# A change to a kernel

A Trainium2 kernel in raw Bass. Each change is traced through the code before it is run; then its result is given, and at the end why.

## The inputs

From the reference program:

~~~python
kernel_name = 'mk_gnn_resnorm_d4_gnn_r32_b4bd69'
~~~

The reference program's inputs, by name, type and shape:

~~~text
x: float32 [50000, 128]
src: int32 [50000]
dst: int32 [50000]
edge_attr_128: float32 [50000, 128]
edge_weight1: float32 [50000, 1]
L0_gnn_W: float32 [128, 128]
L0_gnn_b: float32 [128]
L0_gnn_ln_gamma: float32 [128]
L0_gnn_ln_beta: float32 [128]
L1_gnn_ln_in_g: float32 [128]
L1_gnn_ln_in_b: float32 [128]
L1_gnn_Wq: float32 [3, 128, 256]
L1_gnn_bq: float32 [3, 256]
L1_gnn_Wk: float32 [3, 128, 256]
L1_gnn_bk: float32 [3, 256]
L1_gnn_Wv: float32 [3, 128, 256]
L1_gnn_bv: float32 [3, 256]
L1_gnn_We: float32 [3, 1, 256]
L1_gnn_Wskip: float32 [3, 128, 128]
L1_gnn_bskip: float32 [3, 128]
L1_gnn_ln_g: float32 [3, 128]
L1_gnn_ln_b: float32 [3, 128]
L2_gnn_adj_norm_sp: float32 [1]
L2_gnn_W_l: float32 [128, 128]
L2_gnn_b_l: float32 [128]
L2_gnn_W_r: float32 [128, 128]
L2_gnn_gamma: float32 [128]
L2_gnn_beta: float32 [128]
L3_gnn_Wq: float32 [128, 128]
L3_gnn_bq: float32 [128]
L3_gnn_Wk: float32 [128, 128]
L3_gnn_bk: float32 [128]
L3_gnn_Wv: float32 [128, 128]
L3_gnn_bv: float32 [128]
L3_gnn_We: float32 [128, 128]
L3_gnn_Wskip: float32 [128, 128]
L3_gnn_bskip: float32 [128]
L3_gnn_Wbeta: float32 [384, 1]
L3_gnn_ln_gamma: float32 [128]
L3_gnn_ln_beta: float32 [128]
~~~

## The kernel

This version passes the check below. Parts that the changes do not touch are left out, as marked.

~~~python
from contextlib import ExitStack
import concourse.bass as bass
import concourse.mybir as mybir
import numpy as np
F32 = mybir.dt.float32
BF16 = mybir.dt.bfloat16
F16 = mybir.dt.float16
I32 = mybir.dt.int32
ALU = mybir.AluOpType
ACT = mybir.ActivationFunctionType
AX = mybir.AxisListType
P = 128
D = 128
J = 7
U = 4
SCORE, SHARE = 2, 1
EAHEAD = 5
JN = 7
UB = 8
RING = 4
# ... lines 21 to 38 left out
def wait(eng, sem, value, passed=None):
    if isinstance(value, int) and value <= 0:
        return
    eng.wait_ge(sem, value)
    if passed is not None and not isinstance(value, int):
        eng.sem_inc(passed, 1)
class Chain:
    def __init__(self, eng, sem, per=0):
        self.eng, self.sem, self.per, self.base, self.n = eng, sem, per, 0, 0
# ... lines 48 to 84 left out
class Chunk:
# ... lines 86 to 88 left out
        self.there = not isinstance(t, int) or 0 <= self.n < k.NB
    def slot(self, ring):
        return self.u % ring
    def count(self, per, more):
        return self.n * per + more
    def use(self, ring):
        return self.t * (UB // ring) + self.u // ring
# ... lines 96 to 98 left out
    def __init__(self, eng, sem, passed, shared=False):
        self.passed = passed
        self.eng, self.sem, self.shared, self.per, self.chunk, self.n = eng, sem, shared, None, None, 0
# ... lines 102 to 146 left out
        self.count = sb(f"{name}_count", [P, 1])
# ... lines 148 to 222 left out
def setup(k):
    nc, A = k.nc, k.a
    NB, COLS, T = k.NB, k.COLS, k.T
    with ExitStack() as c:
        sb = lambda n, s, d=F32: c.enter_context(nc.sbuf_tensor(k.name(n), s, d))
        ps = lambda n: c.enter_context(nc.psum_tensor(k.name(n), [P, 512], F32))
        sem = lambda n: k.semaphore(n)
# ... lines 230 to 232 left out
        slot_i, slot, end, upto = cols("slot_i", I32), cols("slot"), cols("end"), cols("upto")
        a0, a1, count, before = cols("a0"), cols("a1"), cols("count"), cols("before")
# ... lines 235 to 246 left out
        any_end, small = sb("any_end", [P, 1]), sb("small", [P, 6])
# ... lines 248 to 258 left out
        rooting, rooted, passed = sem("rooting"), sem("rooted"), sem("passed")
        idx_in = [sem(f"idx_in{u}") for u in range(UB)]
        got_in = [sem(f"got_in{u}") for u in range(UB)]
# ... lines 262 to 268 left out
        with nc.Block() as b:
            @b.sync
            def _(sp):
# ... lines 272 to 277 left out
                def one(t, u):
                    ch = Chunk(k, t, u, EAHEAD)
                    if ch.there:
                        wait(sp, got_in[ch.slot(UB)], ch.use(UB) * 16 * J)
                        sp.dma_start(idx[:, ch.slot(UB), :], src[:, ch.n, :]).then_inc(idx_in[ch.slot(UB)], 16)
                    ch = Chunk(k, t, u)
                    if ch.there:
                        wait(sp, got_in[ch.slot(UB)], (ch.use(UB) + 1) * 16 * J)
# ... lines 286 to 296 left out
            def _(pool):
# ... lines 298 to 312 left out
                def one(t, u):
                    ch, i = Chunk(k, t, u), u % UB
                    wait(pool, idx_in[i], (ch.use(UB) + 1) * 16, passed)
                    wait(pool, put_out[i], ch.use(UB) * 16, passed)
                    for j in range(J):
                        pool.indirect_dma_start(got[:, i, j, :], None, A["x"],
                                                bass.IndirectOffsetOnAxis(ap=idx[:, i, j : j + 1], axis=0)).then_inc(got_in[i], 16)
                walk(k, pool, one, 0, 0)
            @b.scalar
            def _(act):
# ... lines 323 to 325 left out
                act.activation(guess[:], guess[:], ACT.Exp, scale=-0.5).then_inc(rooted, 1)
            @b.vector
            def _(dve):
# ... lines 329 to 366 left out
                step(dve.tensor_copy(small[:, 4:5], later[:, 0:1]))
                step(dve.tensor_copy(small[:, 5:6], before[:, COLS - 1 : COLS]))
# ... lines 369 to 375 left out
                step(dve.tensor_reduce(small[:, 0:1], k.join[:], AX.X, ALU.max))
                step(dve.tensor_tensor(small[:, 0:1], small[:, 0:1], any_end[:], ALU.mult))
                step(dve.tensor_tensor(small[:, 1:2], small[:, 0:1], first_slot[:], ALU.mult))
                step(dve.tensor_scalar(small[:, 2:3], small[:, 0:1], -FAR, FAR, ALU.mult, ALU.add))
                step(dve.tensor_tensor(small[:, 1:2], small[:, 1:2], small[:, 2:3], ALU.add))
                step(dve.tensor_copy(k.join_row[:], small[:, 1:2]))
                step(dve.tensor_copy(k.joined[:], small[:, 0:1]))
                step(dve.tensor_tensor(small[:, 1:2], small[:, 0:1], dst[:, 0:1], ALU.mult))
                step(dve.tensor_tensor(small[:, 1:2], small[:, 1:2], small[:, 2:3], ALU.add))
                step(dve.tensor_copy(k.head_out[:], small[:, 1:2]))
                step(dve.tensor_scalar(head[:], head[:], small[:, 0:1], None, ALU.mult))
                step(dve.tensor_scalar(rowt[:], upper[:], -FAR, FAR, ALU.mult, ALU.add))
                step(dve.tensor_tensor(rowt[:], rowt[:], row_ps[:, 2 * P : 3 * P], ALU.add))
                step(dve.tensor_reduce(small[:, 2:3], rowt[:], AX.X, ALU.min))
                step(dve.tensor_scalar(place[:], later[:], small[:, 2:3], None, ALU.min))
                step(dve.tensor_copy(field(rec, PLACE), col(place)))
                step(dve.scalar_tensor_tensor(rowt[:], row_ps[:, 3 * P : 4 * P], 1.0, lower[:], ALU.add, ALU.mult))
                step(dve.tensor_reduce(small[:, 2:3], rowt[:], AX.X, ALU.max))
                step(dve.tensor_scalar(small[:, 2:3], small[:, 2:3], -1.0, None, ALU.add))
                step(dve.memset(tmp[:, 0:1], -1.0))
                step(dve.tensor_copy(tmp[:, 1:COLS], before[:, 0 : COLS - 1]))
                step(dve.tensor_scalar(tmp[:], tmp[:], small[:, 2:3], None, ALU.max))
# ... lines 398 to 496 left out
            def _(pe):
# ... lines 498 to 501 left out
                pe.transpose(row_ps[:, 2 * P : 3 * P], wide(small[:, 4:5], P), k.ident[:])
                pe.transpose(row_ps[:, 3 * P : 4 * P], wide(small[:, 5:6], P), k.ident[:]).then_inc(told, 1)
# ... lines 504 to 530 left out
class LogNorm:
    SETS = 1
    def __init__(self, k, c, i):
# ... lines 534 to 542 left out
        self.passed = k.semaphore(f"passed{i}")
# ... lines 544 to 555 left out
    def log(self, act, c):
# ... lines 557 to 561 left out
        act.activation(flat(self.guess), flat(self.guess), ACT.Exp, scale=-0.5).then_inc(self.guessed, 1)
# ... lines 563 to 596 left out
class Norm:
    def __init__(self, k, c, i):
# ... lines 599 to 604 left out
        self.passed = k.semaphore(f"passed{i}")
# ... lines 606 to 629 left out
class Flow:
# ... lines 631 to 633 left out
        sem = lambda n: k.semaphore(n)
# ... lines 635 to 650 left out
        self.made, self.z_in, self.passed = sem("made"), sem("z_in"), sem("passed")
# ... lines 652 to 660 left out
    def wait_rec(self, eng, c):
        eng.wait_ge(self.rec_in[c.slot(UB)], (c.use(UB) + 1) * 16)
    def wait_loaded(self, eng, c):
        eng.wait_ge(self.loaded[c.slot(UB)], (c.use(UB) + 1) * 16 * self.n_loaded)
    def wait_got(self, eng, c):
        eng.wait_ge(self.got[c.slot(UB)], (c.use(UB) + 1) * 16 * JN * self.n_got)
    def wait_stored(self, eng, c):
        wait(eng, self.stored[c.slot(RING)], c.use(RING) * 16 * self.n_out)
    def wait_z(self, dve, c):
        dve.wait_ge(self.z_in, c.count(NG, NG))
    def run(self, ins, gathers, outs, srcs, weights, dve_stages, act_stages, pool_stages, prep=False, pe_stages=(), sp_stages=(),
# ... lines 672 to 680 left out
        with nc.Block() as b:
# ... lines 682 to 773 left out
            def _(pool):
                def fetch(pool, c):
                    i = c.slot(UB)
                    wait(pool, self.rec_in[i], (c.use(UB) + 1) * 16, self.passed)
# ... lines 778 to 835 left out
def gcn(k):
    nc, A = k.nc, k.a
    bc = lambda n: A[n].partition_broadcast(P)
    with ExitStack() as c:
        sb = lambda n, s, d=F32: c.enter_context(nc.sbuf_tensor(k.name(n), s, d))
        sem = lambda n: k.semaphore(n)
# ... lines 842 to 854 left out
        def weigh(act, c):
# ... lines 856 to 860 left out
            wait(act, put_out[c.slot(RING)], c.use(RING) * 16)
# ... lines 862 to 896 left out
        def apply_second(act, c):
            n.wait_stored(act, c)
            act.wait_ge(src_out[c.slot(UB)], (c.use(UB) + 1) * 16)
# ... lines 900 to 1015 left out
def merge_softmax(k, sb, sem, ps, co, tail, head, head_m, head_z, out, W):
# ... lines 1017 to 1023 left out
        sem(n) for n in ("rowed", "exped", "exp_in", "turned", "weighed", "untangled", "msummed", "out_of", "mdone")]
    tm = lambda h: co.m[:, h, J : J + 1]
    tz = lambda h: co.z[:, h, J : J + 1]
    with nc.Block() as b:
# ... lines 1028 to 1039 left out
        def _(act):
            for h in range(H):
                act.wait_ge(exp_in, h + 1)
                act.activation(s[:, 3:4], s[:, 2:3], ACT.Exp)
                act.activation(e[:], e[:], ACT.Exp).then_inc(exped, 1)
# ... lines 1045 to 1080 left out
        sem = lambda n: k.semaphore(n)
# ... lines 1082 to 1140 left out
                step(dve.tensor_scalar(only[:], k.spread[:], gain[:], None, ALU.mult))
                step(dve.tensor_copy(spread[:], only[:]))
                step(dve.tensor_copy(spread[:, 0:1], shift[:]))
                dve.nop().then_inc(spreads, 1)
                dve.wait_ge(made, 1)
                step(dve.tensor_copy(qt[:].rearrange("p h d -> p (h d)"), p_q[:, 0 : 2 * D]))
                step(dve.tensor_copy(kt[:].rearrange("p h d -> p (h d)"), p_k[:, 0 : 2 * X1]))
                dve.nop().then_inc(copied, 1)
                step(dve.tensor_copy(k.w_own[:], p_own[:, 0 : 2 * D]))
                step(dve.tensor_scalar(k.w_val[:].rearrange("p h d -> p (h d)"), p_v[:, 0 : 2 * D], 0.5, None, ALU.mult))
                step(dve.tensor_scalar(b3[:], p_b[0:3, 0:D], 0.5, None, ALU.mult))
                split_in_three(step, dve, b3, rest, parts, k.b_msg[:], k.ident)
                dve.wait_ge(folded, 1)
                step(dve.tensor_copy(k.w_qk[:], p_y[:, 0 : 2 * X1]))
def conv(k, table, out, last):
    nc = k.nc
    H = 2
    with ExitStack() as c:
        tile = lambda n, s, d=F32: c.enter_context(nc.sbuf_tensor(k.name(n), s, d))
        sem = lambda n: k.semaphore(n)
        psum = lambda n: c.enter_context(nc.psum_tensor(k.name(n), [P, 512], F32))
        rec = tile("rec", [P, UB, FIELDS, J], I32)
        xs = tile("xs", [P, UB, J, X1])
        xd = tile("xd", [P, UB, J, D])
        own = tile("own", [P, 2, J, D])
        xt = tile("xt", [P, 2, 2 * D])
        junk = tile("junk", [P, 2, H, X1])
        st = tile("st", [P, RING, J, KEPT])
        z, e, o = tile("z", [P, RING, J, 4 * D]), tile("e", [P, 2, J, D]), tile("o", [P, RING, J, D])
        if last:
            y2, res = tile("y2", [P, RING, J, D]), tile("res", [P, 2, J, D])
        co = Coef(tile, H)
        norm = LogNorm(k, c, 0)
        norm2 = LogNorm(k, c, 1) if last else None
        p_t = [psum(f"p_t{i}") for i in range(2)]
        p_y = [psum(f"p_y{i}") for i in range(2)]
        p_a = [psum(f"p_a{i}") for i in range(2)]
        p_m = [psum(f"p_m{i}") for i in range(2)]
        rec_in = [sem(f"rec_in{u}") for u in range(UB)]
        got_in = [sem(f"got_in{u}") for u in range(UB)]
        own_in = [sem(f"own_in{u}") for u in range(2)]
        kept = [sem(f"kept{u}") for u in range(RING)]
        stored = [sem(f"stored{u}") for u in range(RING)]
        res_in = [sem(f"res_in{u}") for u in range(2)]
        turned, copied, y_made, scored = [sem(n) for n in ("turned", "copied", "y_made", "scored")]
        exp_in, exped, shares, weighted = [sem(n) for n in ("exp_in", "exped", "shares", "weighted")]
        st_turned, st_copied, m_made, own_made = [sem(n) for n in ("st_turned", "st_copied", "m_made", "own_made")]
        coef_done, state_done, z_done, begun = [sem(n) for n in ("coef_done", "state_done", "z_done", "begun")]
        e_in, e_out, resid = [sem(n) for n in ("e_in", "e_out", "resid")]
        wgt_done, resid_done, root_done, root2_done = [sem(n) for n in ("wgt_done", "resid_done", "root_done", "root2_done")]
        affine_done, small_done, res_free, passed = sem("affine_done"), sem("small_done"), sem("res_free"), sem("passed")
        beside_done = sem("beside_done")
        finished = (norm2 if last else norm).applied
        recf = rec[:].bitcast(F32)
        scale = float(D) ** -0.5
        STORE = 7 if last else 4
        halves = lambda t: t.rearrange("p (h x) -> p h x", h=H)
        state_of = lambda r, j: halves(st[:, r, j, 0 : 2 * D])
        flat = lambda t: t.rearrange("p j d -> p (j d)")
        every = lambda g: g[:].unsqueeze(1).to_broadcast([P, JN, D])
        def value_turn(pe, a, i):
            for h in range(H):
                ins = pe.transpose(p_a[i][:, h * D : (h + 1) * D], halves(a)[:, h, :], k.ident[:])
            return ins
        def value_product(pe, i, a):
            pe.matmul(p_m[i][:, 0:D], a[:, 0:D], k.w_val[:, 0, :], start=False, stop=False)
            return pe.matmul(p_m[i][:, 0:D], a[:, D : 2 * D], k.w_val[:, 1, :], start=False, stop=True)
        at_of = lambda c, j: z[:, c.slot(RING), j, 0 : 2 * D]
        part = lambda c, n: z[:, c.slot(RING), :, n * D : (n + 1) * D]
        two = lambda c, j: (c.u * J + j) % 2
        behind = lambda c, i: column(k, c.t, c.u - SCORE, 0, i - 1)
        with nc.Block() as b:
            @b.sync
            def _(sp):
                for u in range(RING):
                    sp.sem_inc(stored[u], 16)
                def one(t, u):
                    c = Chunk(k, t, u, EAHEAD)
                    if c.there:
                        wait(sp, resid, c.count(1, 1 - UB), passed)
                        sp.dma_start(rec[:, c.slot(UB)].rearrange("p f j -> p (f j)"),
                                     k.meta[:, c.n].rearrange("p f j -> p (f j)")).then_inc(rec_in[c.slot(UB)], 16)
                    c = Chunk(k, t, u, 2)
                    if c.there:
                        wait(sp, turned, c.count(J, 1 + J), passed)
                        sp.dma_start(flat(own[:, c.slot(2)]), rows(table)[:, c.n, :]).then_inc(own_in[c.slot(2)], 16)
                    if last:
                        c = Chunk(k, t, u, -2)
                        if c.there:
                            wait(sp, res_free, c.count(1, -1), passed)
                            sp.dma_start(flat(res[:, c.slot(2)]), rows(k.res)[:, c.n, :]).then_inc(res_in[c.slot(2)], 16)
                    c = Chunk(k, t, u)
                    if c.there:
                        wait(sp, state_done, c.count(J * H, J * H), passed)
                        sp.dma_start(rows(k.states)[:, c.n, :], st[:, c.slot(RING)].rearrange("p j x -> p (j x)")).then_inc(kept[c.slot(RING)], 16)
                    c = Chunk(k, t, u, -STORE)
                    if c.there:
                        wait(sp, finished, c.count(1, 1), passed)
                        sp.dma_start(rows(out)[:, c.n, :], flat(o[:, c.slot(RING)])).then_inc(stored[c.slot(RING)], 16)
                walk(k, sp, one, EAHEAD, STORE)
                for u in range(RING):
                    sp.wait_ge(kept[u], k.NB // RING * 16)
                    sp.wait_ge(stored[u], k.NB // RING * 16 + 16)
            @b.gpsimd
            def _(pool):
                def one(t, u):
                    c, i = Chunk(k, t, u), u % UB
                    wait(pool, rec_in[i], (c.use(UB) + 1) * 16, passed)
                    for j in range(J):
                        pool.indirect_dma_start(xs[:, i, j, 0:D], None, table,
                                                bass.IndirectOffsetOnAxis(ap=rec[:, i, SRC, j : j + 1], axis=0)).then_inc(got_in[i], 16)
                        pool.indirect_dma_start(xd[:, i, j, :], None, table,
                                                bass.IndirectOffsetOnAxis(ap=rec[:, i, PLACE, j : j + 1], axis=0)).then_inc(got_in[i], 16)
                walk(k, pool, one, 0, 0)
            @b.tensor
            def _(pe):
                def turn(c, i):
                    own_c, own_i = behind(c, i)
                    if not (c.there or own_c.there):
                        return
                    if i == 0 and c.there:
                        pe.wait_ge(got_in[c.slot(UB)], (c.use(UB) + 1) * 32 * J)
                    if own_i == 0 and own_c.there:
                        pe.wait_ge(own_in[own_c.slot(2)], (own_c.use(2) + 1) * 16)
                    wait(pe, copied, c.count(J, i - 1))
                    if c.there:
                        ins = pe.transpose(p_t[two(c, i)][:, 0:D], xd[:, c.slot(UB), i, :], k.ident[:])
                    if own_c.there:
                        ins = pe.transpose(p_t[two(c, i)][:, D : 2 * D], own[:, own_c.slot(2), own_i, :], k.ident[:])
                    ins.then_inc(turned, 1)
                def product(c, i):
                    own_c, own_i = behind(c, i)
                    if not (c.there or own_c.there):
                        return
                    pe.wait_ge(copied, c.count(J, i + 1))
                    if own_c.there:
                        wait(pe, st_copied, own_c.count(J, own_i - 1))
                        ins = pe.matmul(p_a[two(own_c, own_i)][:, 2 * D : 4 * D], xt[:, two(c, i), D : 2 * D], k.w_own[:], start=True, stop=True)
                    if c.there:
                        wait(pe, scored, c.count(J, i - 1))
                        ins = pe.matmul(p_y[two(c, i)][:, 0 : H * X1], xt[:, two(c, i), 0:D], k.w_qk[:], start=True, stop=True)
                    ins.then_inc(y_made, 1)
                def turn_state(c, j):
                    pe.wait_ge(state_done, c.count(J * H, (j + 1) * H))
                    value_turn(pe, st[:, c.slot(RING), j, 0 : 2 * D], two(c, j)).then_inc(st_turned, 1)
                def value(c, j):
                    wait(pe, z_done, c.count(J, j - 1))
                    pe.matmul(p_m[two(c, j)][:, 0:D], k.ones_bf[:], k.b_msg[:], start=True, stop=False)
                    pe.wait_ge(st_copied, c.count(J, j + 1))
                    value_product(pe, two(c, j), at_of(c, j)).then_inc(m_made, 1)
                def one(t, u):
                    for j in range(J):
                        for shift, step in ((1, turn), (0, product)):
                            c, i = column(k, t, u, SCORE, j + shift)
                            step(c, i)
                        for shift, step in ((-1, turn_state), (-2, value)):
# ... lines 1297 to 1300 left out
            @b.scalar
            def _(act):
                act.preload_act_table_set("natural_log_exp_and_others")
                def carry(c, i):
                    own_c, own_i = behind(c, i)
                    if not (c.there or own_c.there):
                        return
                    a, z_ = (0 if c.there else D), (2 * D if own_c.there else D)
                    act.wait_ge(turned, c.count(J, i + 1))
                    wait(act, y_made, c.count(J, i - 1))
                    act.activation(xt[:, two(c, i), a:z_], p_t[two(c, i)][:, a:z_], ACT.Copy).then_inc(copied, 1)
                def weigh(c, j):
                    r = c.slot(RING)
                    if j == 0:
                        act.wait_ge(shares, c.count(1, 1))
                        wait(act, kept[r], c.use(RING) * 16)
                        wait(act, st_turned, c.count(J, (1 - RING) * J))
                    for h in range(H):
                        ins = act.activation(state_of(r, j)[:, h, :], xs[:, c.slot(UB), j, 0:D], ACT.Copy,
                                             scale=co.b[:, c.slot(2), h, j : j + 1])
                    ins.then_inc(weighted, 1)
                def carry_state(c, j):
                    act.wait_ge(st_turned, c.count(J, j + 1))
                    act.activation(z[:, c.slot(RING), j, :], p_a[two(c, j)][:], ACT.Copy).then_inc(st_copied, 1)
                def apply(c, n_, v, o_, rs, skip=0):
                    for r in rs:
                        n_.apply_one(act, c, v, o_, r, skip)
                def one(t, u):
                    mid, c1, c3, c5, c6 = [Chunk(k, t, u, lag) for lag in (SHARE, -1, -3, -5, -6)]
                    for j in range(J):
                        if j == co.EXP and mid.there:
                            act.wait_ge(exp_in, mid.count(1, 1))
                            act.activation(co.ex[:], co.ex[:], ACT.Exp).then_inc(exped, 1)
                        c, i = column(k, t, u, SCORE, j + 1)
                        carry(c, i)
                        for shift, step in ((-1, carry_state), (1, weigh)):
                            c, i = column(k, t, u, 0, j + shift)
                            if c.there:
                                step(c, i)
                        if j == 0 and c3.there:
                            norm.log(act, c3)
                        if j >= 3 and c3.there:
                            target = y2[:, c3.slot(RING)] if last else o[:, c3.slot(RING)]
                            if j == 3 and not last:
                                wait(act, stored[c3.slot(RING)], c3.use(RING) * 16 + 16)
                            apply(c3, norm, part(c3, 2), target, range(2 * (j - 3), min(2 * (j - 2), J)),
                                  0 if last else 1)
                        if j == 4 and c1.there:
                            act.wait_ge(e_in, c1.count(1, 1))
                            act.activation(e[:, c1.slot(2)], e[:, c1.slot(2)], ACT.Exp).then_inc(e_out, 1)
                        if last and c6.there and j < 3:
                            if j == 0:
                                wait(act, stored[c6.slot(RING)], c6.use(RING) * 16 + 16)
                            apply(c6, norm2, y2[:, c6.slot(RING)], o[:, c6.slot(RING)], ((0, 1, 2), (3, 4), (5, 6))[j])
                        if last and c5.there and j == 1:
                            norm2.log(act, c5)
                walk(k, act, one, SCORE + 1, 6 if last else 3)
            @b.vector
            def _(dve):
                begin = Chain(dve, begun)
                co.begin(begin, dve)
                begin(dve.memset(st[:, RING - 1, J - 1], 0.0))
                begin(dve.memset(xs[:, :, :, D:X1], 1.0))
                if not last:
                    begin(dve.memset(o[:, :, :, 0:1], 1.0))
                coef, wgt = Steps(dve, coef_done, passed), Steps(dve, wgt_done, passed)
                state, zs = Steps(dve, state_done, passed, shared=True), Steps(dve, z_done, passed, shared=True)
                res_, root, root2, affine, small = [Steps(dve, x, passed) for x in (resid_done, root_done, root2_done, affine_done, small_done)]
                beside = Steps(dve, beside_done, passed, shared=True)
                field = lambda c, f: recf[:, c.slot(UB), f, :]
                def score(c, j):
                    dve.wait_ge(y_made, c.count(J, j + 1))
                    wait(dve, scored, c.count(J, j - 1))
                    for h in range(H):
                        ins = dve.tensor_tensor_reduce(junk[:, two(c, j), h], p_y[two(c, j)][:, h * X1 : (h + 1) * X1],
                                                       xs[:, c.slot(UB), j, :], scale, 0.0, ALU.mult, ALU.add,
                                                       co.A[:, c.slot(2), h, 1 + j : 2 + j])
                    ins.then_inc(scored, 1)
                def add_state(c, j):
                    dve.wait_ge(weighted, c.count(J, j + 1))
                    state.land()
                    r = c.slot(RING)
                    prev = state_of(r, j - 1) if j else state_of((r - 1) % RING, J - 1)
                    mine = state_of(r, j)
                    state.put(*[dve.scalar_tensor_tensor(mine[:, h, :], prev[:, h, :], co.g[:, c.slot(2), h, j : j + 1],
                                                         mine[:, h, :], ALU.mult, ALU.add) for h in range(H)])
                def add_own(c, j):
                    v = part(c, 2)[:, j]
                    dve.wait_ge(m_made, c.count(J, j + 1))
                    zs.put(dve.scalar_tensor_tensor(v, p_m[two(c, j)][:, 0:D], field(c, END)[:, j : j + 1], v, ALU.mult, ALU.add))
                def one(t, u):
                    ahead, mid, c, c1, c2, c3, c4, c5 = [Chunk(k, t, u, lag) for lag in (SCORE, SHARE, 0, -1, -2, -3, -4, -5)]
                    if ahead.there:
                        i = ahead.slot(UB)
                        wgt.at(ahead)
                        dve.wait_ge(got_in[i], (ahead.use(UB) + 1) * 32 * J)
                        wait(dve, weighted, ahead.count(J, (1 - UB) * J))
                        wgt(dve.tensor_copy(xs[:, i, :, 0:1], field(ahead, WGT).unsqueeze(2)))
# ... lines 1399 to 1402 left out
                    if c.there:
                        dve.wait_ge(beside_done, c.count(2, 2))
                        state.at(c)
                    if c2.there:
                        res_.at(c2)
                    def coefficients(n):
                        if mid.there and n is not None:
                            co.level(n, coef, dve, mid.slot(2), field(mid, SAME))
                    for j in range(J):
                        if mid.there and j == co.ASK:
                            coef.land()
                            dve.nop().then_inc(exp_in, 1)
                        if mid.there and j == 4:
                            dve.wait_ge(exped, mid.count(1, 1))
                        coefficients(co.EARLY.get(j))
                        if mid.there and j == 6:
                            dve.nop().then_inc(shares, 1)
                        if c.there:
                            add_state(c, j)
                        if ahead.there:
                            score(ahead, j)
                        coefficients(co.MIDDLE.get(j))
                        cz, i = column(k, t, u, 0, j - 2)
                        if cz.there:
                            if i == 0:
                                zs.at(cz)
                            add_own(cz, i)
                            if i == J - 1:
                                zs.land()
                                zs.end()
                        v = part(c2, 2)
                        if last and c4.there:
                            v4 = y2[:, c4.slot(RING)]
                            if j == 0:
                                affine.at(c4)
                                dve.wait_ge(norm.applied, c4.count(1, 1))
                                affine(dve.tensor_tensor(v4, v4, every(k.ln_g), ALU.mult))
                            if j == 1:
                                affine(dve.tensor_tensor(v4, v4, every(k.ln_b), ALU.add))
                            if j == 2:
                                dve.wait_ge(res_in[c4.slot(2)], (c4.use(2) + 1) * 16)
                                affine(dve.tensor_tensor(v4, v4, res[:, c4.slot(2)], ALU.add))
                                dve.nop().then_inc(res_free, 1)
                            if j == 4:
                                norm2.stats(dve, affine, c4, v4)
                                affine.end()
                        if j == (0 if last else 3) and c2.there:
                            dve.wait_ge(e_out, c2.count(1, 1))
                            res_(dve.scalar_tensor_tensor(v, v, 0.0, e[:, c2.slot(2)], ALU.max, ALU.add))
                        if j == 1 and c3.there:
                            root.at(c3)
                            norm.root(dve, root, c3)
                            root.end()
                        if j == 2 and c1.there:
                            small.at(c1)
                            small(dve.tensor_scalar(e[:, c1.slot(2)], part(c1, 2), 0.0, None, ALU.min))
                            dve.nop().then_inc(e_in, 1)
                            small.end()
                        if j == (3 if last else 4) and c2.there:
                            res_(dve.tensor_tensor(v, v, part(c2, 3), ALU.add))
                            dve.nop().then_inc(resid, 1)
                        if last and j == 3 and c5.there:
                            root2.at(c5)
                            norm2.root(dve, root2, c5)
                            root2.end()
                        if j == 5 and c2.there:
                            norm.stats(dve, res_, c2, v)
                            res_.end()
                    if mid.there:
                        coef.land()
                        coef.end()
                        r = mid.slot(RING)
                        wait(dve, kept[r], mid.use(RING) * 16)
                        beside.at(mid)
                        beside.put(dve.tensor_copy(st[:, r, :, 2 * D : 2 * D + H], co.m[:, :, 1:].rearrange("p h j -> p j h")),
                                   dve.tensor_copy(st[:, r, :, 2 * D + H : KEPT], co.z[:, :, 1:].rearrange("p h j -> p j h")))
                        beside.end()
                    if c.there:
                        state.land()
                        state.end()
                walk(k, dve, one, SCORE, 5 if last else 3)
        room, used = xd[:].rearrange("p r j d -> p (r j d)"), [0]
        def sb(n, s):
            used[0] += s[-1] * (s[1] if len(s) == 3 else 1)
            t = room[:, used[0] - s[-1] * (s[1] if len(s) == 3 else 1) : used[0]]
            return t.rearrange("p (a b) -> p a b", a=s[1]) if len(s) == 3 else t
        at = sb("at", [P, H * D])
        kept_row, mine, fix = sb("kept_row", [P, KEPT]), sb("mine", [P, D]), sb("fix", [P, H, D])
        also = sb("also", [P, D])
        mt, zf, ef = [sb(x, [P, D]) for x in ("mt", "zf", "ef")]
        of = mt
        cleared, fetched = sem("cleared"), sem("fetched")
        with nc.Block() as b:
            @b.gpsimd
            def _(pool):
                pool.memset(kept_row[:], 0.0).then_inc(cleared, 1)
                pool.memset(mine[:], 0.0).then_inc(cleared, 1)
                pool.memset(also[:], 0.0).then_inc(cleared, 1)
                pool.wait_ge(cleared, 3)
                row = bass.IndirectOffsetOnAxis(ap=k.join_row[:], axis=0)
                pool.indirect_dma_start(kept_row[:], None, k.states, row, bounds_check=k.NR - 1, oob_is_err=False).then_inc(fetched, 16)
                pool.indirect_dma_start(mine[:], None, table, row, bounds_check=k.NR - 1, oob_is_err=False).then_inc(fetched, 16)
                pool.indirect_dma_start(also[:], None, k.res, row, bounds_check=k.NR - 1, oob_is_err=False).then_inc(fetched, 16)
                pool.wait_ge(fetched, 48)
        merge_softmax(k, sb, sem, [p_t[0], p_t[1], p_y[0]], co, state_of(RING - 1, J - 1), halves(kept_row[:, 0 : 2 * D]),
                      kept_row[:, 2 * D : 2 * D + H], kept_row[:, 2 * D + H : KEPT], fix, D)
        f_turned, f_copied, f_made, f_out, f_low, f_exp, f_put, f_done = [
            sem(n) for n in ("f_turned", "f_copied", "f_made", "f_out", "f_low", "f_exp", "f_put", "f_done")]
        norms = [RowNorm(k, c, i) for i in range(2 if last else 1)]
        with nc.Block() as b:
# ... lines 1513 to 1521 left out
            def _(act):
# ... lines 1523 to 1526 left out
                act.activation(ef[:], ef[:], ACT.Exp).then_inc(f_exp, 1)
            @b.vector
            def _(dve):
# ... lines 1530 to 1539 left out
                if not last:
                    step(dve.memset(of[:, 0:1], 1.0))
                if last:
# ... lines 1543 to 1555 left out
def sage(k):
    nc, A = k.nc, k.a
    table, out = k.tab[0], k.tab[1]
    with ExitStack() as c:
        sb = lambda n, s, d=F32: c.enter_context(nc.sbuf_tensor(k.name(n), s, d))
        sem = lambda n: k.semaphore(n)
# ... lines 1562 to 1566 left out
        with ExitStack() as c2:
            w_turned, w_done = sem("w_turned"), sem("w_done")
            pw = c2.enter_context(nc.psum_tensor(k.name("pw"), [P, 512], F32))
# ... lines 1570 to 1591 left out
        def edges(dve, step, c):
# ... lines 1593 to 1595 left out
            wait(dve, put_out[r], c.use(RING) * 16)
# ... lines 1597 to 1617 left out
        def log(act, c):
# ... lines 1619 to 1621 left out
            act.activation(R(guess, c), R(guess, c), ACT.Exp, scale=-0.5).then_inc(guessed, 1)
# ... lines 1623 to 1760 left out
def angle(k):
# ... lines 1762 to 1765 left out
    with ExitStack() as c:
        sb = lambda n, s, d=F32: c.enter_context(nc.sbuf_tensor(k.name(n), s, d))
        sem = lambda n: k.semaphore(n)
# ... lines 1769 to 1791 left out
        rec_in, got_in, own_in, edge_in = ring("rec_in", UB), ring("got_in", RING), ring("own_in", UB), ring("edge_in", RING)
        kept, put_out = ring("kept", UB), ring("put_out", RING)
        w_in, w_ready, turned, copied, made, v_out = [sem(x) for x in ("w_in", "w_ready", "turned", "copied", "made", "v_out")]
        exp_in, exped, scored, passed = [sem(x) for x in ("exp_in", "exped", "scored", "passed")]
        coef_done, state_done, reduced, share_done, beside_done, begun = [
            sem(x) for x in ("coef_done", "state_done", "reduced", "share_done", "beside_done", "begun")]
        gate_in, gate_out, gated, part_in, doubled, mixed, resid = [
            sem(x) for x in ("gate_in", "gate_out", "gated", "part_in", "doubled", "mixed", "resid")]
# ... lines 1800 to 1808 left out
        with ExitStack() as c2:
            tb = lambda n, s, d=F32: c2.enter_context(nc.sbuf_tensor(k.name(n), s, d))
# ... lines 1811 to 1814 left out
            with nc.Block() as b:
# ... lines 1816 to 1831 left out
                def _(dve):
# ... lines 1833 to 1842 left out
                    step(dve.tensor_tensor(tmp[:], w_own[:, 0:D], wb[:, 1, :], ALU.mult))
                    step(dve.tensor_reduce(w_own[:, D : D + 1], tmp[:], AX.X, ALU.add))
                    step(dve.tensor_copy(full[:, 0 : 2 * D], b4[:, 0:2, :].rearrange("p s d -> p (s d)")))
                    with_gate(heads(full[:, 2 * D :], V), b4[:, 2, :], 3)
                    split_in_three(step, dve, full, rest, parts, b_qkv[:], k.ident)
                    step(dve.tensor_copy(full[:, 0:D], b4[:, 3, :]))
                    step(dve.tensor_tensor(tmp[0:3], b4[:, 3, :], wb[0:3, 1, :], ALU.mult))
                    step(dve.tensor_reduce(full[:, D : D + 1], tmp[0:3], AX.X, ALU.add))
                    part = slice(0, D + 1)
                    split_in_three(step, dve, full[:, part], rest[:, part], parts[:, :, part], b_own[:], k.ident)
                    co.begin(step, dve)
                    step(dve.memset(st[:, UB - 1, J - 1], 0.0))
        with nc.Block() as b:
            @b.sync
            def _(sp):
                def one(t, u):
                    c = Chunk(k, t, u, EAHEAD)
                    if c.there:
                        wait(sp, gated, c.count(1, 1 - UB), passed)
                        sp.dma_start(rec[:, c.slot(UB)].rearrange("p f j -> p (f j)"),
                                     k.meta[:, c.n].rearrange("p f j -> p (f j)")).then_inc(rec_in[c.slot(UB)], 16)
                    c = Chunk(k, t, u, 3)
                    if c.there:
                        wait(sp, turned, c.count(J, (1 - RING) * J), passed)
                        sp.dma_start(flat(edge[:, c.slot(RING)]), rows(A["edge"])[:, c.n, :]).then_inc(edge_in[c.slot(RING)], 16)
                        wait(sp, resid, c.count(1, 1 - UB), passed)
                        sp.dma_start(flat(own[:, c.slot(UB)]), rows(table)[:, c.n, :]).then_inc(own_in[c.slot(UB)], 16)
                    c = Chunk(k, t, u)
                    if c.there:
                        wait(sp, state_done, c.count(J * 2, J * 2), passed)
                        sp.dma_start(rows(k.angles)[:, c.n, :], flat(st[:, c.slot(UB)])).then_inc(kept[c.slot(UB)], 16)
                    c = Chunk(k, t, u, -4)
                    if c.there:
                        wait(sp, put_out[c.slot(RING)], c.use(RING) * 16 * J, passed)
                        sp.dma_start(nodes[:, c.slot(RING)], k.meta[:, c.n, NODE, :]).then_inc(node_in[c.slot(RING)], 16)
                walk(k, sp, one, EAHEAD, 4)
                for u in range(UB):
                    sp.wait_ge(kept[u], k.TN * 16)
            @b.gpsimd
            def _(pool):
                def one(t, u):
                    c = Chunk(k, t, u, AHEAD)
                    i, r = c.slot(UB), c.slot(RING)
                    if c.there:
                        wait(pool, rec_in[i], (c.use(UB) + 1) * 16, passed)
                        wait(pool, turned, c.count(J, (1 - RING) * J), passed)
                        for j in range(J):
                            for tile, f in ((xs, SRC), (xd, PLACE)):
                                pool.indirect_dma_start(tile[:, r, j, :], None, table,
                                                        bass.IndirectOffsetOnAxis(ap=rec[:, i, f, j : j + 1], axis=0)).then_inc(got_in[r], 16)
                    c = Chunk(k, t, u, -6)
                    if c.there:
                        wait(pool, node_in[c.slot(RING)], (c.use(RING) + 1) * 16, passed)
                        wait(pool, second.applied, c.count(1, 1), passed)
                        for j in range(J):
                            pool.indirect_dma_start(k.out, bass.IndirectOffsetOnAxis(ap=nodes[:, c.slot(RING), j : j + 1], axis=0),
                                                    o[:, c.slot(RING), j, :], None).then_inc(put_out[c.slot(RING)], 16)
                walk(k, pool, one, AHEAD, 6)
                for u in range(RING):
                    pool.wait_ge(put_out[u], k.NB // RING * 16 * J)
            @b.tensor
            def _(pe):
                def turn(c, j):
                    i, r = c.slot(UB), c.slot(RING)
                    if j == 0:
                        pe.wait_ge(got_in[r], (c.use(RING) + 1) * 32 * J)
                        pe.wait_ge(edge_in[c.slot(RING)], (c.use(RING) + 1) * 16)
                        pe.wait_ge(own_in[i], (c.use(UB) + 1) * 16)
                    wait(pe, copied, c.count(J, j - 1))
                    for s, x in enumerate((xs[:, r, j, :], xd[:, r, j, :], edge[:, r, j, :], own[:, i, j, :])):
                        ins = pe.transpose(p_t[two(c, j)][:, s * D : (s + 1) * D], x, k.ident[:])
                    ins.then_inc(turned, 1)
                def product(c, j):
                    m, r = p_q[four(c, j)], p_o[two(c, j)]
                    wait(pe, scored, c.count(J, j - 3))
                    pe.matmul(m[:, 0:QKV], k.ones_bf[:], b_qkv[:], start=True, stop=False)
                    wait(pe, v_out, c.count(J, j - 1))
                    pe.matmul(r[:, 0 : D + 1], k.ones_bf[:], b_own[:], start=True, stop=False)
                    pe.wait_ge(copied, c.count(J, j + 1))
                    src, dst_, att, mine = [xt[:, two(c, j), s * D : (s + 1) * D] for s in range(4)]
                    pe.matmul(m[:, D:QKV], src, w_kv[:], start=False, stop=False)
                    pe.matmul(m[:, D:QKV], att, w_ee[:], start=False, stop=False)
                    pe.matmul(m[:, 0:D], dst_, w_q[:], start=False, stop=True)
                    pe.matmul(r[:, 0 : D + 1], mine, w_own[:], start=False, stop=True).then_inc(made, 1)
                def one(t, u):
                    for j in range(J):
                        for shift, step in ((1, turn), (0, product)):
                            c, i = column(k, t, u, SCORE, j + shift)
                            if c.there:
                                step(c, i)
                walk(k, pe, one, SCORE + 1, 0)
            @b.scalar
            def _(act):
                act.preload_act_table_set("natural_log_exp_and_others")
# ... lines 1937 to 1940 left out
                def values(c, j):
                    r = c.slot(UB)
                    if j == 0:
                        wait(act, mixed, c.count(1, 1 - UB))
                        wait(act, kept[r], c.use(UB) * 16)
# ... lines 1946 to 1949 left out
                def one(t, u):
                    mid, c1, c2, c3, c4, c5 = [Chunk(k, t, u, lag) for lag in (SHARE, -1, -2, -3, -4, -5)]
                    for j in range(J):
                        if j == co.EXP and mid.there:
                            act.wait_ge(exp_in, mid.count(1, 1))
                            act.activation(co.ex[:], co.ex[:], ACT.Exp).then_inc(exped, 1)
# ... lines 1956 to 1964 left out
                        if j == 2 and c2.there:
                            i = c2.slot(UB)
                            wait(act, turned, c2.count(J, J))
                            act.activation(own[:, i], own[:, i], ACT.Copy, scale=2.0).then_inc(doubled, 1)
                        if j == 3 and c1.there:
                            act.wait_ge(gate_in, c1.count(1, 1))
                            act.activation(gate[:, c1.slot(2), 0], gate[:, c1.slot(2), 0], ACT.Exp, scale=-1.0).then_inc(gate_out, 1)
                        if j == 4 and c2.there:
                            first.log(act, c2)
                        if j >= 4 and c5.there:
                            if j == 4:
                                act.wait_ge(node_in[c5.slot(RING)], (c5.use(RING) + 1) * 16)
                            for r in ((0, 1, 2), (3, 4), (5, 6))[j - 4]:
                                second.apply_one(act, c5, e[:, c5.slot(RING)], o[:, c5.slot(RING)], r)
                        if j in (5, 6) and c1.there:
                            if j == 5:
                                act.wait_ge(gated, c1.count(1, 1))
                                wait(act, first.applied, c1.count(1, -1))
                            for r in ((0, 1, 2), (3, 4, 5, 6))[j - 5]:
                                ins = act.activation(y[:, c1.slot(2), r, :], z[:, c1.slot(RING), r, 0:D], ACT.Copy,
                                                     scale=gate[:, c1.slot(2), 1, r : r + 1])
# ... lines 1986 to 1989 left out
            def _(dve):
# ... lines 1991 to 2013 left out
                def one(t, u):
                    ahead, mid, c, c1, c2, c3, c4, c5 = [Chunk(k, t, u, lag) for lag in (SCORE, SHARE, 0, -1, -2, -3, -4, -5)]
# ... lines 2016 to 2019 left out
                    if ahead.there:
                        sums.at(ahead)
                        dve.wait_ge(rec_in[ahead.slot(UB)], (ahead.use(UB) + 1) * 16)
# ... lines 2023 to 2028 left out
                    for j in range(J):
# ... lines 2030 to 2044 left out
                        if j == 0 and c1.there:
                            r, g = c1.slot(UB), gate[:, c1.slot(2)]
                            logit.at(c1)
                            logit(dve.tensor_reduce(g[:, 0], st[:, r, :, 0 : H * V].rearrange("p j (h v) -> p j h v", v=V)[:, :, :, W],
                                                    AX.X, ALU.add))
                            logit(dve.tensor_tensor(g[:, 0], g[:, 0], field(c1, END), ALU.mult))
                            logit(dve.tensor_tensor(g[:, 0], g[:, 0], z[:, c1.slot(RING), :, D], ALU.add))
# ... lines 2052 to 2054 left out
                        if j == 2 and c2.there:
                            stats.at(c2)
                            first.stats(dve, stats, c2, y[:, c2.slot(2)])
                            stats.end()
                        v4 = e[:, c4.slot(RING)]
                        if c4.there:
# ... lines 2061 to 2066 left out
                            if j == 4:
                                dve.wait_ge(doubled, c4.count(1, 1))
                                affine(dve.scalar_tensor_tensor(v4, v4, 0.0, own[:, c4.slot(UB)], ALU.max, ALU.add))
                                dve.nop().then_inc(resid, 1)
# ... lines 2071 to 2077 left out
                        if j == 4 and c1.there:
                            g = gate[:, c1.slot(2)]
                            beta.at(c1)
                            dve.wait_ge(gate_out, c1.count(1, 1))
                            beta(dve.tensor_scalar(g[:, 0], g[:, 0], 1.0, None, ALU.add))
                            beta(dve.reciprocal(g[:, 1], g[:, 0]))
                            beta(dve.tensor_tensor(g[:, 2], g[:, 1], field(c1, END), ALU.mult))
                            beta(dve.tensor_tensor(g[:, 2], field(c1, END), g[:, 2], ALU.subtract))
                            dve.nop().then_inc(gated, 1)
                            beta.end()
                        if j == 6 and c2.there:
                            root.at(c2)
                            first.root(dve, root, c2)
# ... lines 2091 to 2104 left out
                    if c1.there:
                        r, g = c1.slot(UB), gate[:, c1.slot(2)]
                        mix.at(c1)
                        dve.wait_ge(part_in, c1.count(1, 1))
                        yv = y[:, c1.slot(2)]
# ... lines 2110 to 2138 left out
        with nc.Block() as b:
# ... lines 2140 to 2146 left out
            def _(act):
# ... lines 2148 to 2150 left out
                act.activation(gf[:, 0:1], gf[:, 0:1], ACT.Exp, scale=-1.0).then_inc(f_exp, 1)
# ... lines 2152 to 2251 left out
~~~

## The check

Each version is built for the chip and then run in the instruction-level simulator with its race detector on. The run must end, and the outputs must be finite and agree with the reference within bounds. A version can fail by a data race, a semaphore race, a deadlock, NaN or inf, wrong values, a read of memory that it has not written, or a refusal by the build. The simulator fills memory that was never written with NaN and refuses most reads of bytes that still belong to an earlier tile.

## Change 1, to the kernel above

~~~diff
--- before.py
+++ after.py
@@ -1247,6 +1247,8 @@
                     c, i = Chunk(k, t, u), u % UB
                     wait(pool, rec_in[i], (c.use(UB) + 1) * 16, passed)
                     for j in range(J):
+                        if j > 1:
+                            wait(pool, got_in[i], c.use(UB) * 32 * J + 32 * (j - 1), passed)
                         pool.indirect_dma_start(xs[:, i, j, 0:D], None, table,
                                                 bass.IndirectOffsetOnAxis(ap=rec[:, i, SRC, j : j + 1], axis=0)).then_inc(got_in[i], 16)
                         pool.indirect_dma_start(xd[:, i, j, :], None, table,
@@ -1887,6 +1889,8 @@
                         wait(pool, rec_in[i], (c.use(UB) + 1) * 16, passed)
                         wait(pool, turned, c.count(J, (1 - RING) * J), passed)
                         for j in range(J):
+                            if j > 1:
+                                wait(pool, got_in[r], c.use(RING) * 32 * J + 32 * (j - 1), passed)
                             for tile, f in ((xs, SRC), (xd, PLACE)):
                                 pool.indirect_dma_start(tile[:, r, j, :], None, table,
                                                         bass.IndirectOffsetOnAxis(ap=rec[:, i, f, j : j + 1], axis=0)).then_inc(got_in[r], 16)
~~~

### Trace

1. What each hunk alters.
Hunk 1, `conv`, pool queue: for j > 1, a wait on `got_in[i]` (i = u % UB, eight semaphores) for `c.use(UB) * 32 * J + 32 * (j - 1)` comes before the two gathers into `xs` and `xd`.
Hunk 2, `angle`, pool queue: the same on `got_in[r]` (r = `c.slot(RING)`, four semaphores) with `c.use(RING)`.
No buffer, bank, shape or index changes. With a register value, `wait` also runs `eng.sem_inc(passed, 1)`.

2. Hunk 1, the counts. Each j issues two gathers, each `.then_inc(got_in[i], 16)`, so a column is worth 32 and a use is worth 224 with J = 7. The printed consumers wait for `(c.use(UB) + 1) * 32 * J`, which agrees.
For use 0 in slot 0, before column 2 there are four gathers issued, worth 64, and the wait asks for 32. Before column 4 there are 128 issued and 96 asked. Before column 6 there are 192 issued and 160 asked.
For use 3 the base is 672: column 2 asks 704 with 736 issued, and column 6 asks 832 with 864 issued.

3. Can a new wait hang the pool queue? The target is always 32 below what that same queue has already issued, and the gathers depend on nothing later on it. `rec_in` was waited for before j = 0. Every wait is reachable, so a deadlock is closed by the `then_inc(got_in[i], 16)` of both gathers in earlier columns.

4. Do older uses of slot i disturb the count? `rec` for chunk n is loaded only after `wait(sp, resid, c.count(1, 1 - UB), passed)`, a count of n - 7, which is chunk n - 8 past its residual. The chain to that residual passes `dve.wait_ge(got_in[i], (ahead.use(UB) + 1) * 32 * J)` for chunk n - 8. The base of 224 per use has therefore landed before the new use starts. This question closes: only gathers of the current use are in flight.

5. Which increments can meet the wait within one use? Before column 2 the gathers in flight are xs0, xd0, xs1 and xd1, 16 each, all on one semaphore. The wait for base + 32 is meant to say that column 0 has landed. It can instead be met by xs1 + xd1, by xs0 + xs1, or by a mixture of partial counts.
The Trainium skill's DMA page says that a DMA's 16 is posted by SDMA engines that finish independently, and that when two DMAs in flight share one semaphore a later one's early completions can fill the count.
Does the common queue put the gathers in order? The same page says that nothing orders DMAs across the 16 engines, and names only the completion semaphore at its full count as the order. Issue order on the pool queue does not close this.
Before column 6, twelve gathers of the use have been issued and ten gathers' worth is asked for. Earlier waits do not fix which ones are outstanding, so the ambiguity remains at each of j = 2 to 6.

6. Was such a wait there before? The printed consumers of this semaphore in `conv` wait only for multiples of 224, the total of all that can be outstanding in the slot. `pool.wait_ge(fetched, 48)` likewise asks for the sum of three gathers. Those have one possible set of increments; the new waits do not.

7. Does it harm data? Nothing reads `xs` or `xd` on the strength of the intermediate wait: the next instruction is another gather into column j, a disjoint destination. The consumers still wait for the full 224. Values and memory ordering stay sound, so no data race, NaN or wrong value follows. The defect is in the semaphore alone.

8. Hunk 2. `got_in` has RING = 4 slots, and `use(RING)` is t * 2 + u // 4. `(c.use(RING) + 1) * 32 * J` in `turn` agrees with the base. Reuse is guarded by `wait(pool, turned, c.count(J, (1 - RING) * J), passed)`, a count of 7(n - 3), so chunk n - 4 has been turned and its gathers have landed. Within a use the situation of step 5 repeats: before j = 2, 64 in flight and 32 asked.

9. The extra `sem_inc(passed, 1)`: `passed` is already raised after every such register-valued wait on pool and sync. No printed line waits on it; whether an omitted line does cannot be judged, and the finding does not rest on it.

10. Weighing. Deadlock, values and memory order close. What remains is a wait below the outstanding total on a semaphore fed by several unordered gathers. It occurs in each chunk, first in `conv` at column 2 of the first chunk. The check runs with a race detector, and a wait that different increments can meet is a fault on every schedule. The forecast is a semaphore race; a pass remains possible only if same-queue gathers are treated as ordered.

Verdict before the run: it fails with a semaphore race (chance of passing: 10 in 100).

### Result

The version failed with a semaphore race.

~~~text
SemaphoreRace: Pool (I-9664) waits for semaphore $114 got_in0_345 >= 32, which can be met by Pool (I-9652) (incremented it to 16), Pool (I-9655) (incremented it to 32) and also by Pool (I-9658) (incremented it to 48), Pool (I-9661) (incremented it to 64): on hardware the wait may pass after either.
~~~

## Trying a fix

Step 5 found this. Pool I-9664 is the column 2 wait of chunk 0 on `got_in0_345 >= 32`; I-9652 and I-9655 are xs0 and xd0, while I-9658 and I-9661 are xs1 and xd1, which can fill the same 32.

~~~diff
--- before.py
+++ after.py
@@ -1248,6 +1248,6 @@
                     wait(pool, rec_in[i], (c.use(UB) + 1) * 16, passed)
                     for j in range(J):
-                        if j > 1:
-                            wait(pool, got_in[i], c.use(UB) * 32 * J + 32 * (j - 1), passed)
+                        if j > 1 and j % 2 == 0:
+                            wait(pool, got_in[i], c.use(UB) * 32 * J + 32 * j, passed)
                         pool.indirect_dma_start(xs[:, i, j, 0:D], None, table,
                                                 bass.IndirectOffsetOnAxis(ap=rec[:, i, SRC, j : j + 1], axis=0)).then_inc(got_in[i], 16)
@@ -1890,6 +1890,6 @@
                         wait(pool, turned, c.count(J, (1 - RING) * J), passed)
                         for j in range(J):
-                            if j > 1:
-                                wait(pool, got_in[r], c.use(RING) * 32 * J + 32 * (j - 1), passed)
+                            if j > 1 and j % 2 == 0:
+                                wait(pool, got_in[r], c.use(RING) * 32 * J + 32 * j, passed)
                             for tile, f in ((xs, SRC), (xd, PLACE)):
                                 pool.indirect_dma_start(tile[:, r, j, :], None, table,
~~~

At columns 2, 4 and 6 the target is base + 64, 128 and 192, exactly what the pool queue has issued, so one set of increments meets it and later ones follow the wait. At most two columns stay in flight, as before, and nothing asked for is unissued, so no deadlock. Both kernels are mended. The remaining risk is the extra raising of `passed` or a fault elsewhere that the first one hid. Chance of passing: 91 in 100.

The patched version passed the check.

The run confirms that asking for everything issued, at columns 2, 4 and 6, is accepted in both blocks together; neither hunk ran alone, and the patched version was not run on a chip. It cures the ambiguity and bounds the gathers of one use of a slot to two columns in flight. "At most two columns stay in flight" is false across chunks: the next chunk uses another slot's semaphore, so column 6 of an earlier chunk can still be in flight beside the new columns. "As before" is false of the bound within a use: the earlier partial count did not say which columns had landed. The overlap of columns 1 and 2, 3 and 4, and 5 and 6 is given up.

## Why change 1 failed

The deciding rule comes from the Trainium skill's DMA page: DMAs that share a semaphore finish independently, so a total below all that is outstanding does not say which have landed.

Before the change, `(c.use(UB) + 1) * 32 * J` and `(c.use(RING) + 1) * 32 * J` asked for whole uses, and the reuse guards on `resid` and `turned` kept the next use's gathers behind them.

By the code a chip's data would not be harmed. The checker objects to a real ambiguity that protects no data here.

The trace in hindsight. Step 5 decided it. Steps 2, 4 and 8 recount correctly: base 224 per use, 704 of 736, 832 of 864, n - 7, 7(n - 3).

Step 9 is false if read across the whole kernel: "after every such register-valued wait on pool and sync". In `setup`, both printed sync waits on `got_in` omit `passed`; in `conv` and `angle` the printed waits bear it out. Its doubt about omitted waiters on `passed` is not settled by the failing result; the patched version, which raises `passed` at three added waits per full chunk when they are register-valued, met no fault there.

Step 10's reservation about same-queue gathers being ordered is settled for this checker: it does not order their increments.

To carry over. When a wait is added between DMAs that share a semaphore, compare what its target asks beyond the count already known to have landed with every other increment of that semaphore that can arrive before the wait passes. A target that asks for only part of that can be met by different DMAs, unless each increment it does not count is ordered after the wait or after the increments it counts.
